# A change to a kernel

A Trainium2 kernel in raw Bass. Each change is traced through the code before it is run; then its result is given, and at the end why.

## The inputs

From the reference program:

~~~python
kernel_name = 'mk_dlrm_tower_d1_rec_r8_3a6094'
~~~

The reference program's inputs, by name, type and shape:

~~~text
r_dense_features: float32 [512, 128]
ids: int32 [512, 26]
tbl_0: float32 [1000, 128]
tbl_1: float32 [125000, 128]
tbl_2: float32 [12500, 128]
tbl_3: float32 [12500, 128]
tbl_4: float32 [1000, 128]
tbl_5: float32 [12500, 128]
tbl_6: float32 [1250, 128]
tbl_7: float32 [1000, 128]
tbl_8: float32 [1000, 128]
tbl_9: float32 [1250, 128]
tbl_10: float32 [1000, 128]
tbl_11: float32 [1250, 128]
tbl_12: float32 [1250, 128]
tbl_13: float32 [12500, 128]
tbl_14: float32 [12500, 128]
tbl_15: float32 [12500, 128]
tbl_16: float32 [1000, 128]
tbl_17: float32 [1250, 128]
tbl_18: float32 [1000, 128]
tbl_19: float32 [1000, 128]
tbl_20: float32 [1250, 128]
tbl_21: float32 [1250, 128]
tbl_22: float32 [1000, 128]
tbl_23: float32 [1250, 128]
tbl_24: float32 [1000, 128]
tbl_25: float32 [1000, 128]
W_top1: float32 [607, 512]
b_top1: float32 [512]
W_top2: float32 [512, 256]
b_top2: float32 [256]
W_top3: float32 [256, 1]
~~~

## The kernel

This version passes the check below.

~~~python
import concourse.bass as bass
from concourse import mybir
from contextlib import ExitStack
B, F, D = 512, 26, 128
P = 128
TILES = B // P
H1, H2 = 512, 256
VOCAB = 1000
MATCHED = [0, 4, 7, 8, 16, 18, 19]
GATHERED = [f for f in range(F) if f not in MATCHED]
NM, NG = len(MATCHED), len(GATHERED)
NV = F + 1
SLOT_VECTORS = [0] + [1 + f for f in MATCHED] + [1 + f for f in GATHERED]
G0 = 1 + NM
SLOTS = 32
ROWS = 8
TP = VOCAB // ROWS
MASKS = ROWS
DVE_MASKS = ROWS - 1
HALF = NV // 2
MERGED = HALF + 1
KC = -(-MERGED // 4)
KX = [len(range(x, MERGED, 4)) for x in range(4)]
KROWS = [SLOTS * min(4, MERGED - 4 * g) for g in range(KC)]
GROUPS = [list(range(NG))[i:i + 4] for i in range(0, NG, 4)]
NJ = P // 4
BATCHES = [[(0, 8), (8, 16), (16, 24), (24, 32)], [(0, 8), (8, 16), (16, 32)], [(0, 16), (16, 24), (24, 32)],
           [(0, 8), (8, 16), (16, 24), (24, 32)]]
def serves_itself(k, a):
    return 1 <= a - k <= HALF
def pair_rows():
    out = []
    for k in range(MERGED):
        for a in range(NV):
            c = k if serves_itself(k, a) else k + HALF + 1
            if c < NV and c != a:
                u, v = sorted((SLOT_VECTORS[c], SLOT_VECTORS[a]))
                row = D + v - 1 if u == 0 else D + F + (u - 1) * F - u * (u - 1) // 2 + v - u - 1
                out.append((k // 4, SLOTS * (k % 4) + a, row))
    assert len({row for _, _, row in out}) == len(out) == NV * (NV - 1) // 2
    return out
def program(nc, dense, ids, ids_row, tables, w1p, w1, own_rows, b1, w2, b2, w3, out):
    fp32, f32r, i32 = mybir.dt.float32, mybir.dt.float32r, mybir.dt.int32
    ALU, ACT = mybir.AluOpType, mybir.ActivationFunctionType
    ctx = ExitStack()
    with ctx:
        def sb(name, shape, dt=fp32):
            return ctx.enter_context(nc.sbuf_tensor(name, shape, dt))
        def ps(name, shape):
            return ctx.enter_context(nc.psum_tensor(name, shape, fp32))
        def sem(name):
            return ctx.enter_context(nc.semaphore(name))
        ident = sb("ident", [P, P])
        row_no = sb("row_no", [TP, ROWS])
        minus_row = sb("minus_row", [TP, ROWS])
        distance = sb("distance", [TP, B])
        idx = sb("idx", [P, TILES, F], i32)
        idsb = sb("idsb", [P, NM, B], i32)
        raw = sb("raw", [TP, 2, ROWS * D])
        hi = [sb(f"hi{i}", [TP, ROWS * D], f32r) for i in range(2)]
        lo = [sb(f"lo{i}", [TP, ROWS * D], f32r) for i in range(2)]
        mask = [sb(f"mask{i}", [TP, B], f32r) for i in range(MASKS)]
        rows = sb("rows", [P, TILES, NG, D])
        dense_sb = sb("dense_sb", [P, TILES, D])
        embT = sb("embT", [P, B, SLOTS])
        denseT = sb("denseT", [P, TILES, 4, P // 4])
        own = sb("own", [P, KC], i32)
        pairsT = [sb(f"pairsT{i}", [P, KC, 4, NJ]) for i in range(2)]
        w1_sb = sb("w1_sb", [P, KC, H1])
        w1a = sb("w1a", [P, H1])
        w1b = sb("w1b", [P, H1])
        w1d = sb("w1d", [P, H1])
        w2_sb = sb("w2_sb", [P, H1 // P, H2])
        w3_sb = sb("w3_sb", [P, H2 // P])
        b1_sb = sb("b1_sb", [P, H1 // P])
        b2_sb = sb("b2_sb", [P, H2 // P])
        h1 = sb("h1", [P, H1 // P, P])
        h2 = sb("h2", [P, H2 // P, P])
        y = sb("y", [1, B])
        bank = ps("bank", [P, 2, 512])
        wide = ps("wide", [P, 16, P])
        acc = [ps(f"acc{i}", [P, 4, P]) for i in range(2)]
        ids_in = sem("ids_in")
        idsb_in = [sem(f"idsb_in{m}") for m in range(NM)]
        raw_in = [sem("raw_in0"), sem("raw_in1")]
        dense_in = sem("dense_in")
        w1_in = sem("w1_in")
        w_in = sem("w_in")
        rows_in = [[sem(f"rows_in{t}_{g}") for g in range(len(GROUPS))] for t in range(TILES)]
        ident_zero = sem("ident_zero")
        ident_ready = sem("ident_ready")
        row_no_ready = sem("row_no_ready")
        spare_ready = sem("spare_ready")
        w1d_ready = sem("w1d_ready")
        hi_ready = sem("hi_ready")
        lo_ready = sem("lo_ready")
        mask_ready = sem("mask_ready")
        minus_row_ready = sem("minus_row_ready")
        act_mask_ready = sem("act_mask_ready")
        distance_ready = sem("distance_ready")
        mask_used = sem("mask_used")
        bank_full = sem("bank_full")
        bank_moved = [sem("bank_moved0"), sem("bank_moved1")]
        match_moved = sem("match_moved")
        wide_full = sem("wide_full")
        base_copied = sem("base_copied")
        wide_moved = sem("wide_moved")
        h1_full = sem("h1_full")
        h1_moved = [sem("h1_moved0"), sem("h1_moved1")]
        h2_full = sem("h2_full")
        h2_moved = [sem("h2_moved0"), sem("h2_moved1")]
        y_full = sem("y_full")
        y_moved = sem("y_moved")
        out_done = sem("out_done")
        LG = len(GROUPS)
        early = [("fields", t, g) for t in range(2) for g in range(LG)]
        steps = [("dense", 0, 0)]
        for m in range(NM):
            take = 0 if m < 1 else 1 if m < NM - 2 else 2
            steps += [("match", m, 0)] + early[:take]
            early = early[take:]
        first = [("gram", 0, n) for n in range(len(BATCHES[0]))]
        steps += first[:2] + early[:1] + first[2:3] + early[1:2] + first[3:] + early[2:]
        steps += [
            ("gram", 1, 0), ("gram", 1, 1), ("fields", 2, 0), ("fields", 2, 1), ("layer1", 0, 0), ("gram", 1, 2),
            ("fields", 2, 2), ("layer2", 0, 0), ("fields", 2, 3), ("layer3", 0, 0), ("fields", 2, 4),
            ("gram", 2, 0), ("fields", 3, 0), ("layer1", 1, 0), ("fields", 3, 1), ("gram", 2, 1), ("gram", 2, 2),
            ("fields", 3, 2), ("layer2", 1, 0), ("fields", 3, 3), ("layer3", 1, 0), ("layer1", 2, 0),
            ("fields", 3, 4), ("layer2", 2, 0), ("gram", 3, 0), ("gram", 3, 1), ("layer3", 2, 0), ("gram", 3, 2),
            ("gram", 3, 3), ("layer1", 3, 0), ("layer2", 3, 0), ("layer3", 3, 0)]
        BANK = ("dense", "fields")
        bank_steps = [s for s in steps if s[0] in BANK]
        wide_steps = [s for s in steps if s[0] == "gram"]
        def bank_no(step):
            return bank_steps.index(step)
        def wide_no(step):
            return wide_steps.index(step)
        def wait_bank_moved(eng, n):
            eng.wait_ge(bank_moved[n % 2], n // 2 + 1)
        def wait_bank_full(eng, step):
            eng.wait_ge(bank_full, bank_no(step) + 1)
        def fields_move(t, g):
            group = GROUPS[g]
            n = bank_no(("fields", t, g)) % 2
            dst = embT[:, t * P:(t + 1) * P, G0 + group[0]:G0 + group[0] + len(group)].rearrange("p b f -> p f b")
            return dst, bank[:, n, 0:len(group) * P].rearrange("p (f b) -> p f b", b=P)
        def merged(t, n, s, x, first):
            j0, j1 = BATCHES[t][n]
            at = j0 % 16
            dst = pairsT[t % 2][SLOTS * x:SLOTS * (x + 1), 0:KX[x], s, j0:j1]
            c = NV * s + first + x
            src = wide[SLOTS * s:SLOTS * (s + 1), at:at + j1 - j0, c:c + 4 * KX[x] - 3:4].rearrange("p j g -> p g j")
            return dst, src
        def moved_by_act(t, g):
            return t < 2 or bank_no(("fields", t, g)) % 2 == 0
        block = ctx.enter_context(nc.Block())
        @block.sync
        def _(sp):
            sp.dma_start(idx[:, :, :], ids.rearrange("(t p) f -> p t f", p=P)).then_inc(ids_in, 16)
            for m, f in enumerate(MATCHED):
                sp.dma_start(idsb[:, m, :], ids_row[m:m + 1, :].to_broadcast([P, B])).then_inc(idsb_in[m], 16)
                if m >= 2:
                    sp.wait_ge(hi_ready, m - 1)
                    sp.wait_ge(lo_ready, m - 1)
                table = tables[f].rearrange("(p r) d -> p (r d)", r=ROWS)
                full = TP // 16 * 16
                sp.dma_start(raw[0:full, m % 2, :], table[0:full, :]).then_inc(raw_in[m % 2], 16)
                sp.dma_start(raw[full:TP, m % 2, :], table[full:TP, :]).then_inc(raw_in[m % 2], 16)
                if m == 0:
                    sp.dma_start(dense_sb[:, :, :], dense.rearrange("(t p) d -> p t d", p=P)).then_inc(dense_in, 16)
            sp.dma_start(w1_sb[:, :, :], w1p.rearrange("p (k n) -> p k n", k=KC)).then_inc(w_in, 16)
            sp.dma_start(w1a[:, :], w1[0:D, :]).then_inc(w1_in, 16)
            sp.dma_start(w1b[:, :], w1[D + F + F * (F - 1) // 2:, :]).then_inc(w1_in, 16)
            sp.dma_start(w2_sb[:, :, :], w2.rearrange("(k p) n -> p k n", p=P)).then_inc(w_in, 16)
            with nc.allow_non_contiguous_dma(reason="small vectors laid on partitions"):
                sp.dma_start(own[:, :], own_rows).then_inc(w_in, 16)
                sp.dma_start(w3_sb[:, :], w3.rearrange("(k p) o -> p (k o)", p=P)).then_inc(w_in, 16)
                sp.dma_start(b1_sb[:, :], b1.rearrange("(k p) -> p k", p=P)).then_inc(w_in, 16)
                sp.dma_start(b2_sb[:, :], b2.rearrange("(k p) -> p k", p=P)).then_inc(w_in, 16)
            sp.wait_ge(y_moved, TILES)
            sp.dma_start(out.rearrange("b o -> o b"), y[:, :]).then_inc(out_done, 16)
            sp.wait_ge(out_done, 16)
        @block.gpsimd
        def _(pool):
            nc.gpsimd.iota(row_no[:, :], pattern=[[1, ROWS]], base=0, channel_multiplier=ROWS,
                           allow_small_or_imprecise_dtypes=True).then_inc(row_no_ready, 1)
            nc.gpsimd.memset(ident[:, :], 0.0).then_inc(ident_zero, 1)
            pool.wait_ge(ident_zero, 1)
            nc.gpsimd.affine_select(out=ident[:, :], in_=ident[:, :], compare_op=ALU.not_equal, fill=1.0, base=0,
                                    pattern=[[-1, P]], channel_multiplier=1).then_inc(ident_ready, 1)
            pool.wait_ge(ids_in, 16)
            for t in range(TILES):
                for g, group in enumerate(GROUPS):
                    for n in group:
                        f = GATHERED[n]
                        pool.indirect_dma_start(
                            out=rows[:, t, n, :], out_offset=None, in_=tables[f],
                            in_offset=bass.IndirectOffsetOnAxis(ap=idx[:, t, f:f + 1], axis=0),
                        ).then_inc(rows_in[t][g], 16)
        @block.scalar
        def _(act):
            def split(m):
                act.wait_ge(raw_in[m % 2], 32 * (m // 2 + 1))
                if m >= 2:
                    act.wait_ge(mask_used, ROWS * (m - 1))
                nc.scalar.activation(hi[m % 2][:, :], raw[:, m % 2, :], ACT.Copy).then_inc(hi_ready, 1)
            def move_bank(step, dst, src):
                n = bank_no(step)
                wait_bank_full(act, step)
                nc.scalar.activation(dst, src, ACT.Copy).then_inc(bank_moved[n % 2], 1)
            def masks(m):
                act.wait_ge(idsb_in[m], 16)
                for r in range(DVE_MASKS, ROWS):
                    if m:
                        act.wait_ge(mask_used, (m - 1) * ROWS + r + 1)
                    nc.scalar.activation(distance[:, :], idsb[0:TP, m, :], ACT.Abs,
                                         bias=minus_row[:, r:r + 1]).then_inc(distance_ready, 1)
                    act.wait_ge(distance_ready, m * (ROWS - DVE_MASKS) + r - DVE_MASKS + 1)
                    nc.scalar.activation(mask[r][:, :], distance[:, :], ACT.Relu, scale=-1.0,
                                         bias=1.0).then_inc(act_mask_ready, 1)
            act.wait_ge(row_no_ready, 1)
            nc.scalar.activation(minus_row[:, :], row_no[:, :], ACT.Copy, scale=-1.0).then_inc(minus_row_ready, 1)
            act.wait_ge(minus_row_ready, 1)
            masks(0)
            split(0)
            for kind, t, k in steps:
                step = (kind, t, k)
                if kind == "dense":
                    src = bank[:, bank_no(step) % 2, :]
                    wait_bank_full(act, step)
                    nc.scalar.activation(denseT[:, :, :, :], src.rearrange("p (t j s) -> p t s j", s=4, t=TILES),
                                         ACT.Copy)
                    move_bank(step, embT[:, :, 0], src)
                elif kind == "match":
                    if t + 1 < NM:
                        split(t + 1)
                    act.wait_ge(mask_used, ROWS * (t + 1))
                    nc.scalar.activation(embT[:, :, 1 + t], acc[t % 2][:, :, :].rearrange("p o b -> p (o b)"),
                                         ACT.Copy).then_inc(match_moved, 1)
                    if t + 1 < NM:
                        masks(t + 1)
                elif kind == "fields" and moved_by_act(t, k):
                    dst, src = fields_move(t, k)
                    move_bank(step, dst, src)
                elif kind == "gram":
                    act.wait_ge(wide_full, wide_no(step) + 1)
                    for s in range(4):
                        for x in range(4):
                            dst, src = merged(t, k, s, x, HALF + 1)
                            last = nc.scalar.activation(dst, src, ACT.Copy)
                        last.then_inc(base_copied, 1)
                elif kind == "layer1":
                    act.wait_ge(h1_full, 2 * t + 1)
                    if t == 0:
                        act.wait_ge(w_in, 16 * 6)
                    for o in range(2):
                        last = nc.scalar.activation(h1[:, o, :], acc[0][:, o, :], ACT.Relu, bias=b1_sb[:, o:o + 1])
                    last.then_inc(h1_moved[0], 1)
                elif kind == "layer2":
                    act.wait_ge(h2_full, 2 * t + 1)
                    nc.scalar.activation(h2[:, 0, :], acc[0][:, 2, :], ACT.Relu,
                                         bias=b2_sb[:, 0:1]).then_inc(h2_moved[0], 1)
        @block.vector
        def _(dve):
            def masks(m, chunks=range(DVE_MASKS)):
                dve.wait_ge(idsb_in[m], 16)
                for r in chunks:
                    if m:
                        dve.wait_ge(mask_used, (m - 1) * ROWS + r + 1)
                    nc.vector.tensor_scalar(mask[r][:, :], idsb[0:TP, m, :], row_no[:, r:r + 1], None,
                                            ALU.is_equal).then_inc(mask_ready, 1)
            def split(m):
                dve.wait_ge(hi_ready, m + 1)
                if m >= 2:
                    dve.wait_ge(mask_used, ROWS * (m - 1))
                nc.vector.tensor_tensor(lo[m % 2][:, :], raw[:, m % 2, :], hi[m % 2][:, :].bitcast(fp32),
                                        ALU.subtract).then_inc(lo_ready, 1)
            def move_bank(step, dst, src):
                n = bank_no(step)
                wait_bank_full(dve, step)
                nc.vector.tensor_copy(dst, src).then_inc(bank_moved[n % 2], 1)
            nc.vector.memset(embT[:, :, NV:SLOTS], 0.0).then_inc(spare_ready, 1)
            nc.vector.memset(wide[:, :, 4 * NV:4 * NV + 1], 0.0).then_inc(spare_ready, 1)
            dve.wait_ge(row_no_ready, 1)
            for kind, t, k in steps:
                step = (kind, t, k)
                if kind == "match":
                    if t == 0:
                        masks(0)
                        split(0)
                    if t + 1 < NM:
                        early_masks = 0 if t == 0 else 3
                        masks(t + 1, range(0, early_masks))
                        split(t + 1)
                        masks(t + 1, range(early_masks, DVE_MASKS))
                elif kind == "fields":
                    if t == 1 and k == 0:
                        dve.wait_ge(w1_in, 32)
                        nc.vector.tensor_tensor(w1d[:, :], w1a[:, :], w1b[:, :], ALU.add).then_inc(w1d_ready, 1)
                    if not moved_by_act(t, k):
                        dst, src = fields_move(t, k)
                        move_bank(step, dst, src)
                elif kind == "gram":
                    if wide_no(step) == 0:
                        dve.wait_ge(w_in, 16 * 6)
                    for s in range(4):
                        dve.wait_ge(base_copied, 4 * wide_no(step) + s + 1)
                        for x in range(4):
                            dst, src = merged(t, k, s, x, 0)
                            part = own[SLOTS * x:SLOTS * (x + 1), 0:KX[x]]
                            last = nc.vector.copy_predicated(dst, part[:, :, None].to_broadcast(dst.shape), src)
                    last.then_inc(wide_moved, 1)
                elif kind == "layer1":
                    dve.wait_ge(h1_full, 2 * t + 2)
                    for o in range(2):
                        last = nc.vector.tensor_scalar(h1[:, 2 + o, :], acc[1][:, o, :], b1_sb[:, 2 + o:3 + o], 0.0,
                                                       ALU.add, ALU.max)
                    last.then_inc(h1_moved[1], 1)
                elif kind == "layer2":
                    dve.wait_ge(h2_full, 2 * t + 2)
                    nc.vector.tensor_scalar(h2[:, 1, :], acc[1][:, 2, :], b2_sb[:, 1:2], 0.0, ALU.add,
                                            ALU.max).then_inc(h2_moved[1], 1)
                elif kind == "layer3":
                    dve.wait_ge(y_full, t + 1)
                    nc.vector.tensor_copy(y[:, t * P:(t + 1) * P].rearrange("o (j s) -> o s j", s=4),
                                          acc[0][0:1, 3, :].rearrange("o (s j) -> o s j", s=4)).then_inc(y_moved, 1)
        @block.tensor
        def _(pe):
            def bank_turn(step):
                n = bank_no(step)
                if n >= 2:
                    wait_bank_moved(pe, n - 2)
                return n % 2
            for kind, t, k in steps:
                step = (kind, t, k)
                if kind == "dense":
                    pe.wait_ge(ident_ready, 1)
                    pe.wait_ge(dense_in, 16)
                    n = bank_turn(step)
                    for i in range(TILES):
                        last = nc.tensor.transpose(bank[:, n, i * P:(i + 1) * P], dense_sb[:, i, :], ident[:, :])
                    last.then_inc(bank_full, 1)
                elif kind == "match":
                    if t >= 2:
                        pe.wait_ge(match_moved, t - 1)
                    dst = acc[t % 2][:, :, :].rearrange("p o b -> p (o b)")
                    pe.wait_ge(hi_ready, t + 1)
                    order = [(r, part) for r in range(ROWS) for part in (hi, lo)]
                    if t == 0:
                        order.sort(key=lambda x: x[1] is lo)
                    for n, (r, part) in enumerate(order):
                        if part is lo:
                            pe.wait_ge(lo_ready, t + 1)
                        elif r < DVE_MASKS:
                            pe.wait_ge(mask_ready, t * DVE_MASKS + r + 1)
                        else:
                            pe.wait_ge(act_mask_ready, t * (ROWS - DVE_MASKS) + r - DVE_MASKS + 1)
                        last = nc.tensor.matmul(dst, part[t % 2][:, r * D:(r + 1) * D], mask[r][:, :],
                                                start=(n == 0), stop=(n == len(order) - 1))
                        if part is lo:
                            last.then_inc(mask_used, 1)
                elif kind == "fields":
                    pe.wait_ge(rows_in[t][k], 16 * len(GROUPS[k]))
                    n = bank_turn(step)
                    for i, g in enumerate(GROUPS[k]):
                        last = nc.tensor.transpose(bank[:, n, i * P:(i + 1) * P], rows[:, t, g, :], ident[:, :])
                    last.then_inc(bank_full, 1)
                elif kind == "gram":
                    if k == 0:
                        u = bank_no(("fields", t, len(GROUPS) - 1))
                        wait_bank_moved(pe, u)
                        wait_bank_moved(pe, u - 1)
                        if t == 0:
                            pe.wait_ge(match_moved, NM)
                    n = wide_no(step)
                    j0, j1 = BATCHES[t][k]
                    before = [m for m, (_, u, v) in enumerate(wide_steps[:n])
                              if BATCHES[u][v][0] % 16 < j0 % 16 + j1 - j0 and
                              j0 % 16 < BATCHES[u][v][0] % 16 + BATCHES[u][v][1] - BATCHES[u][v][0]]
                    if before:
                        pe.wait_ge(wide_moved, before[-1] + 1)
                    else:
                        pe.wait_ge(spare_ready, 2)
                    for j in range(j0, j1):
                        b = t * P + 4 * j
                        last = nc.tensor.matmul(wide[:, j % 16, 0:4 * NV],
                                                embT[:, b:b + 4, :].rearrange("p s a -> p (s a)"),
                                                embT[:, b:b + 4, 0:NV], start=True, stop=True)
                    last.then_inc(wide_full, 1)
                elif kind == "layer1":
                    if t == 0:
                        pe.wait_ge(w_in, 16 * 6)
                        pe.wait_ge(w1d_ready, 1)
                    else:
                        pe.wait_ge(y_moved, t)
                    x = denseT[:, t, :, :].rearrange("p s j -> p (s j)")
                    for o in range(H1 // P):
                        nc.tensor.matmul(acc[o // 2][:, o % 2, :], w1d[:, o * P:(o + 1) * P], x,
                                         start=(o % 2 == 0), stop=False)
                    pe.wait_ge(wide_moved, wide_no(("gram", t, len(BATCHES[t]) - 1)) + 1)
                    for o in range(H1 // P):
                        for g in range(KC):
                            last = nc.tensor.matmul(acc[o // 2][:, o % 2, :],
                                                    w1_sb[0:KROWS[g], g, o * P:(o + 1) * P],
                                                    pairsT[t % 2][0:KROWS[g], g, :, :].rearrange("p s j -> p (s j)"),
                                                    start=False, stop=(o % 2 == 1 and g == KC - 1))
                        if o % 2:
                            last.then_inc(h1_full, 1)
                elif kind == "layer2":
                    for o, i in [(0, 0), (0, 1), (0, 2), (0, 3), (1, 0), (1, 1), (1, 2), (1, 3)]:
                        if o == 0 and i % 2 == 0:
                            pe.wait_ge(h1_moved[i // 2], t + 1)
                        last = nc.tensor.matmul(acc[o][:, 2, :], w2_sb[:, i, o * P:(o + 1) * P], h1[:, i, :],
                                                start=(i == 0), stop=(i == H1 // P - 1))
                        if i == H1 // P - 1:
                            last.then_inc(h2_full, 1)
                elif kind == "layer3":
                    for i in range(H2 // P):
                        pe.wait_ge(h2_moved[i], t + 1)
                    for i in range(H2 // P):
                        last = nc.tensor.matmul(acc[0][0:1, 3, :], w3_sb[:, i:i + 1], h2[:, i, :],
                                                start=(i == 0), stop=(i == H2 // P - 1))
                    last.then_inc(y_full, 1)
def kernel(**inputs):
    import numpy as np
    import concourse.bacc as bacc
    from concourse import mybir
    from concourse.bass_utils import run_bass_kernel_spmd as run
    nc = bacc.Bacc("TRN2", target_bir_lowering=False, num_devices=1)
    data = {name: np.ascontiguousarray(a) for name, a in inputs.items()}
    data["ids_row"] = np.ascontiguousarray(data["ids"].T[MATCHED])
    w1p = np.zeros((P, KC, H1), data["W_top1"].dtype)
    chunk, part, row = (list(x) for x in zip(*pair_rows()))
    w1p[part, chunk] = data["W_top1"][row]
    data["own_rows"] = np.array([[serves_itself(4 * g + p // SLOTS, p % SLOTS) for g in range(KC)]
                                 for p in range(P)], np.int32)
    data["w1p"] = w1p.reshape(P, KC * H1)
    arrays, h = {}, {}
    for name, a in data.items():
        arrays[name + "_in"] = a
        h[name] = nc.dram_tensor(name + "_in", a.shape, mybir.dt.from_np(a.dtype), kind="ExternalInput").ap()
    out = nc.dram_tensor("y_out", (B, 1), mybir.dt.float32, kind="ExternalOutput").ap()
    program(nc, h["r_dense_features"], h["ids"], h["ids_row"], [h[f"tbl_{f}"] for f in range(F)], h["w1p"],
            h["W_top1"], h["own_rows"], h["b_top1"], h["W_top2"], h["b_top2"], h["W_top3"], out)
    r = run(nc, [arrays], core_ids=[0])
    return r.results[0]["y_out"]
~~~

## The check

Each version is built for the chip and then run in the instruction-level simulator with its race detector on. The run must end, and the outputs must be finite and agree with the reference within bounds. A version can fail by a data race, a semaphore race, a deadlock, NaN or inf, wrong values, a read of memory that it has not written, or a refusal by the build. The simulator fills memory that was never written with NaN and refuses most reads of bytes that still belong to an earlier tile. The race detector takes semaphore waits and drains, with what follows from them, as order. Queue order serves between TensorE's matmuls and transposes, except in the row-tile case below; on another engine it does not order a compute instruction's write after an earlier compute instruction's read, whatever the distance. It also counts as data races, when nothing orders them, two engines on one PSUM bank and 32-partition quadrant, reads included; two matmuls from different row tiles of one tiling mode into one bank and quadrant; and two Pool instructions in which different Q7 cores both read or both write the same 16 partitions, the cores being counted from each operand's start partition. A wait on an engine's compute instruction covers its earlier compute instructions. Most reads of SBUF or PSUM bytes last written under another tensor's name are refused, padding included.

## Change 1, to the kernel above

~~~diff
--- before.py
+++ after.py
@@ -122,10 +122,10 @@
         first = [("gram", 0, n) for n in range(len(BATCHES[0]))]
         steps += first[:2] + early[:1] + first[2:3] + early[1:2] + first[3:] + early[2:]
         steps += [
-            ("gram", 1, 0), ("gram", 1, 1), ("fields", 2, 0), ("fields", 2, 1), ("layer1", 0, 0), ("gram", 1, 2),
-            ("fields", 2, 2), ("layer2", 0, 0), ("fields", 2, 3), ("layer3", 0, 0), ("fields", 2, 4),
+            ("gram", 1, 0), ("gram", 1, 1), ("fields", 2, 0), ("layer1", 0, 0), ("gram", 1, 2), ("fields", 2, 1),
+            ("layer2", 0, 0), ("fields", 2, 2), ("layer3", 0, 0), ("fields", 2, 3), ("fields", 2, 4),
             ("gram", 2, 0), ("fields", 3, 0), ("layer1", 1, 0), ("fields", 3, 1), ("gram", 2, 1), ("gram", 2, 2),
-            ("fields", 3, 2), ("layer2", 1, 0), ("fields", 3, 3), ("layer3", 1, 0), ("layer1", 2, 0),
+            ("fields", 3, 2), ("layer2", 1, 0), ("fields", 3, 3), ("layer1", 2, 0), ("layer3", 1, 0),
             ("fields", 3, 4), ("layer2", 2, 0), ("gram", 3, 0), ("gram", 3, 1), ("layer3", 2, 0), ("gram", 3, 2),
             ("gram", 3, 3), ("layer1", 3, 0), ("layer2", 3, 0), ("layer3", 3, 0)]
         BANK = ("dense", "fields")
~~~

### Trace

1. The diff by hunk.
 - First altered line of `steps`: `("layer1", 0, 0)` moves ahead of `("fields", 2, 1)`, and the fields steps 2,1 to 2,3 each slide later. It touches `bank`, `embT`, `acc`, `h1`, `bank_full`, `bank_moved`, `h1_full`.
 - Second altered line: `("layer1", 2, 0)` and `("layer3", 1, 0)` swap. It touches `acc[0]`, `acc[1]`, `h1`, `y`, `y_full`, `y_moved`.

2. First line, the bank indices. `bank_steps` is filtered from `steps`. The fields entries of t=2 still appear as 0,1,2,3,4, and those of t=3 likewise. The dense step has index 0, the ten early fields have 1 to 10, fields(2,0) has 11 and fields(2,4) has 15. Each `n % 2`, each `moved_by_act` result and each `wait_bank_moved(pe, n - 2)` target is therefore unchanged. The gram order is also unchanged, so `wide_no` and the `before` lists keep their values.

3. Can layer1(0) run at its earlier place? PE waits `w_in` 96 and `w1d_ready` 1. The DVE adds `w1d` at fields(1,0), long before. The second wait is `wide_moved` >= 4 for gram(0,3), with `wide_no` 3. Every engine has that gram earlier in its list. `acc` was released by `pe.wait_ge(match_moved, NM)` before gram(0,0). `denseT` was written by ACT before the dense `move_bank`, whose increment covers the earlier ACT instruction, and PE waited on it as bank 0's user at index 2. Nothing here needs fields(2,1).

4. Does gram(1,2) after layer1(0) form a cycle? Its j range is (16, 32), wide slots 0 to 16. The last overlapping batch is gram(1,1), so PE waits `wide_moved` >= 6. DVE order is gram(1,1), layer1(0), gram(1,2). The sixth increment comes before the DVE's wait on `h1_full`, so it arrives. The DVE's `h1_full` >= 2 comes from PE's layer1(0), already issued. There is no cycle.

5. Do layer2(0) and layer3(0) meet new bank neighbours in `acc`? Layer2(0) writes `acc[0]` after `h1_moved[0]` >= 1 and `acc[1]` after `h1_moved[1]` >= 1, the latter waited at o=0, i=2. Layer3(0) waits both `h2_moved` semaphores. The readers of both banks have finished each time. As for `pairsT[0]`, ACT's gram(2,0) copies wait on `wide_full` from a matmul issued after layer1(0). The Trainium skill's TensorE page says matmuls complete in program order, so that rewrite is ordered too.

6. Second line, trip t=2. PE's layer1 branch begins, for t other than 0, with `pe.wait_ge(y_moved, t)`. The values are t=1: 1, t=2: 2, t=3: 3. Who raises `y_moved`? Only the DVE's layer3 branch, by one per step: `nc.vector.tensor_copy(y[...], acc[0][0:1, 3, :]...).then_inc(y_moved, 1)`. Layer3(0) brings it to 1, and layer3(1) brings it to 2.

7. For t=1: layer3(0) stands before gram(2,0), and layer1(1) after fields(3,0). PE has issued layer3(0), `y_full` reaches 1, the DVE copies, and `y_moved` becomes 1. That trip passes.

8. For t=2 the new order is layer2(1), fields(3,3), layer1(2), layer3(1). PE stops at `y_moved` >= 2 while the value is 1. The second increment needs DVE layer3(1), which first takes `dve.wait_ge(y_full, t + 1)`, that is `y_full` >= 2. That value comes only from PE's `last.then_inc(y_full, 1)` in layer3(1), which lies behind the blocked wait in PE's own stream.

9. Could the DVE get there otherwise? It walks the same list and meets layer1(2) first, with `dve.wait_ge(h1_full, 2 * t + 2)` = 6. Layer1(0) and layer1(1) have supplied 4, so the DVE blocks too. ACT blocks at `h1_full` >= 5. SP waits on `y_moved` >= 4. No engine can raise any of these.

10. Is anything met earlier? Steps 2 to 5 left the portion before layer1(2) ordered. The t=2 trip never issues its matmuls, so no overwrite of `acc[0]` follows from the swap. Layer1(3) still follows layer3(2), so t=3 would not have been a second cycle.

11. Weighing: the first line's reordering is harmless. The swap makes PE wait for a copy of a result that PE itself computes only afterwards, with fixed semaphore values on every schedule. The forecast is a hang at PE's `y_moved` >= 2 wait.

Verdict before the run: it deadlocks (chance of passing: 1 in 100).

### Result

The version deadlocked.

~~~text
DeadlockException: Deadlock detected!
simulate(): machine quiescent with 64 timeline(s) still parked — deadlock:
  core 0 I-1052: parked on SemWait { wait: SyncWait { sync_type: semaphore, id: 152, ant_name: Some("h1_full"), wait_mode: sem_ge_imm, wait_value: Some(6), wait_reg: None }, receive_overhead_ns: 7 }
  core 0 I-1684: parked on SemWait { wait: SyncWait { sync_type: semaphore, id: 159, ant_name: Some("y_moved"), wait_mode: sem_ge_imm, wait_value: Some(2), wait_reg: None }, receive_overhead_ns: 29 }
[cut]
~~~

## Trying a fix

Steps 8 and 9 found this fault. I-1684, `y_moved` at 2, is PE's wait in layer1(2); I-1052, `h1_full` at 6, is the DVE's there. The message is cut after these. The repair must put layer3(1) back before layer1(2), which shares `acc[0]`; the other trips keep that order.

~~~diff
--- before.py
+++ after.py
@@ -126,5 +126,5 @@
             ("layer2", 0, 0), ("fields", 2, 2), ("layer3", 0, 0), ("fields", 2, 3), ("fields", 2, 4),
             ("gram", 2, 0), ("fields", 3, 0), ("layer1", 1, 0), ("fields", 3, 1), ("gram", 2, 1), ("gram", 2, 2),
-            ("fields", 3, 2), ("layer2", 1, 0), ("fields", 3, 3), ("layer1", 2, 0), ("layer3", 1, 0),
+            ("fields", 3, 2), ("layer2", 1, 0), ("fields", 3, 3), ("layer3", 1, 0), ("layer1", 2, 0),
             ("fields", 3, 4), ("layer2", 2, 0), ("gram", 3, 0), ("gram", 3, 1), ("layer3", 2, 0), ("gram", 3, 2),
             ("gram", 3, 3), ("layer1", 3, 0), ("layer2", 3, 0), ("layer3", 3, 0)]
~~~

PE issues layer3(1), the DVE's copy raises `y_moved` to 2, and layer1(2) may then overwrite `acc[0]`. The earlier layer1(0) and the later fields of t=2 stay as changed. Their bank numbers, gram numbers and wait counts are those of the passing kernel, and all engines walk one list. The remaining risk is a race behind layer1(2) which the deadlock hid; the waits on `h1_moved`, `h2_moved` and `bank_moved` make it small. Chance of passing: 96 in 100.

The patched version passed the check.

The pass confirms that restoring layer3(1) before layer1(2) cures the deadlock, and that the earlier layer1(0) and later fields steps of t=2 hold in the check; the patched version was not run on a chip. It gives up the swap alone and adds no wait. The forecast's "all engines walk one list" is false: PE, ACT and the DVE loop over `steps`, while SP and Pool do not.

## Why change 1 failed

PE's layer1 of tile t waits for t increments of `y_moved`, so layer3 of tile t-1 has to stand before it in PE's own stream. Before the change every trip kept that order. The rule comes from the code, and the message confirms it. A chip would hang as well: the Trainium skill's page on debugging hangs lists an unsatisfiable set of semaphore waits as a cause. That is not run.

The trace in hindsight. The forecast was right, and steps 6 to 9 decided it. The message does not print ACT's wait for `h1_full` 5 or SP's for `y_moved` 4, but the code supports both. The patched version keeps the first altered line as changed and passed, which bears out steps 2 to 5. The trace named no second fault, and the pass shows none in the part that was kept; it says nothing of what the swap would meet if the wait were loosened.

To carry over. When steps in a list shared by several engines are swapped, recompute each count-based wait of the steps whose order changes, and check that the increments it needs do not depend, directly or through other engines' waits, on a step now later in the waiting engine's own stream.
